# A change to a kernel

A Trainium2 kernel in raw Bass. Each change is traced through the code before it is run; then its result is given, and at the end why.

## The inputs

From the reference program:

~~~python
kernel_name = 'mk_rec_standalone_d1_rec_r8_748985'
_drawn_inputs = setup_inputs
def setup_inputs(seed: int=0):
    np.random.seed(seed)
    _w = jnp.asarray
    def _rec_inputs():
        import jax
        import jax.numpy as jnp
        _rk = jax.random.key(seed)
        r_movie_id = jax.random.randint(jax.random.fold_in(_rk, 1), (2048, 1), 145, 999883, jnp.int32)
        r_target_movie_id = jax.random.randint(jax.random.fold_in(_rk, 2), (2048, 1), 238, 999973, jnp.int32)
        return (r_movie_id, r_target_movie_id)
    r_movie_id, r_target_movie_id = _rec_inputs()
    def _L0_rec_setup():
        import jax, jax.numpy as jnp
        import numpy as np
        VOCAB = 125000
        EMBED = 64
        BATCH = 1024
        NUM_SAMPLED = 1024
        NEG_INF = -1000000000.0
        def _log_uniform_expected_count(ids, num_sampled, range_max):
            idsf = ids.astype(jnp.float32)
            p = (jnp.log(idsf + 2.0) - jnp.log(idsf + 1.0)) / jnp.log(float(range_max) + 1.0)
            return -jnp.expm1(num_sampled * jnp.log1p(-p))
        key = jax.random.key(seed)
        k1, k2, k3, k4, k5, k6 = jax.random.split(key, 6)
        movie_id = jax.random.randint(k1, (BATCH, 1), 0, VOCAB, dtype=jnp.int32)
        target_movie_id = jax.random.randint(k2, (BATCH, 1), 0, VOCAB, dtype=jnp.int32)
        sampled_ids = jax.random.randint(k3, (NUM_SAMPLED,), 0, VOCAB, dtype=jnp.int32)
        front_emb = jax.random.normal(k4, (VOCAB, EMBED), dtype=jnp.float32) * 0.05
        after_emb = jax.random.normal(k5, (VOCAB, EMBED), dtype=jnp.float32) * 0.05
        after_bias = jax.random.normal(k6, (VOCAB,), dtype=jnp.float32) * 0.05
        return {'movie_id': movie_id, 'target_movie_id': target_movie_id, 'sampled_ids': sampled_ids, 'front_emb': front_emb, 'after_emb': after_emb, 'after_bias': after_bias}
    _L0_rec_all = _L0_rec_setup()
    _L0_rec_in = {k: v for k, v in _L0_rec_all.items() if k in ('sampled_ids', 'front_emb', 'after_emb', 'after_bias')}
    del _L0_rec_all
    return {'r_movie_id': r_movie_id, 'r_target_movie_id': r_target_movie_id, 'L0_rec_sampled_ids': _L0_rec_in['sampled_ids'], 'L0_rec_front_emb': _L0_rec_in['front_emb'], 'L0_rec_after_emb': _L0_rec_in['after_emb'], 'L0_rec_after_bias': _L0_rec_in['after_bias']}
def setup_inputs(seed=0):
    import zlib
    import numpy as np
    out = dict(_drawn_inputs(seed))
    spreads = {}
    factors = {'L0_rec_front_emb': 8.0, 'L0_rec_after_emb': 8.0, 'L0_rec_after_bias': 7.005}
    for name, (base, spread) in spreads.items():
        noise = np.random.default_rng([zlib.crc32(name.encode()), seed]).standard_normal(out[name].shape)
        drawn = base * np.exp(spread * noise) if base else spread * noise
        out[name] = jnp.asarray(drawn.astype(out[name].dtype))
    for name, factor in factors.items():
        out[name] = (out[name] * factor).astype(out[name].dtype)
    return out
~~~

## The kernel

This version passes the check below.

~~~python
import math
import numpy as np
import concourse.bass as bass
from concourse import mybir
from concourse.alu_op_type import AluOpType as ALU
from contextlib import ExitStack
P = 128
VOCAB = 125000
EMBED = 64
AUG = EMBED + 1
SAMPLES = 1024
BATCH = 2048
SAMPLE_TILES = SAMPLES // P
TILES = BATCH // P
NEG_INF = -1e9
BANK = 512
SLOTS = 3
QUARTERS = 4
CORR = SAMPLE_TILES + TILES
X_GROUPS = [(0, 1), (1, 2)] + [(t, t + 2) for t in range(2, TILES, 2)]
ACT_MASKS = (0, 2, 4, 6, 8, 10, 12, 13, 15)
SQRT_HALF = 0.70710677
LOG_P = (0.070376836, -0.1151461, 0.116769984)
LOG_Q = (-0.12420141, 0.14249323, -0.16668057)
LOG_R = (0.20000714, -0.24999994, 0.3333333)
LN2_LOW, LN2_HIGH = -0.00021219444, 0.6933594
def log_uniform_loss(nc, ids, sample_row, front, after, out):
    f32, f32r, i32 = mybir.dt.float32, mybir.dt.float32r, mybir.dt.int32
    ACT = mybir.ActivationFunctionType
    ctx = ExitStack()
    with ctx:
        def sb(name, shape, dt=f32):
            return ctx.enter_context(nc.sbuf_tensor(name, shape, dt))
        def sem(name):
            return ctx.enter_context(nc.semaphore(name))
        LAB = SAMPLE_TILES
        MOV = SAMPLE_TILES + TILES
        COLS = MOV + TILES
        id_cols = sb("id_cols", [P, COLS], i32)
        wrap = sb("wrap", [P, COLS])
        wrapped = sb("wrapped", [P, COLS])
        rows = sb("rows", [P, COLS], i32)
        label = sb("label", [P, TILES])
        neg_label = sb("neg_label", [P, TILES])
        sample_ids = sb("sample_ids", [P, SAMPLES], i32)
        ident = sb("ident", [P, P])
        big = sb("big", [P, 1])
        ln_big = sb("ln_big", [P, 1])
        w_rows = sb("w_rows", [P, SAMPLE_TILES, AUG])
        x_rows = sb("x_rows", [P, TILES, AUG])
        t_rows = sb("t_rows", [P, TILES, AUG])
        wT_high = sb("wT_high", [P, SAMPLES], f32r)
        wT_low = sb("wT_low", [P, SAMPLES], f32r)
        xT = sb("xT", [P, BATCH], f32r)
        b_cols = sb("b_cols", [P, SAMPLE_TILES])
        b_split = sb("b_split", [P, SAMPLE_TILES, 2], f32r)
        b_parts = sb("b_parts", [P, SAMPLES], f32r)
        ones = sb("ones", [P, P], f32r)
        masks = sb("masks", [P, TILES, SAMPLES])
        prod = sb("prod", [P, TILES, AUG])
        arg = sb("arg", [P, 2 * CORR])
        expo_i = sb("expo_i", [P, 2 * CORR], i32)
        mant_i = sb("mant_i", [P, 2 * CORR], i32)
        small = sb("small", [P, 2 * CORR])
        expo = sb("expo", [P, 2 * CORR])
        mant_small = sb("mant_small", [P, 2 * CORR])
        r = sb("r", [P, 2 * CORR])
        r2 = sb("r2", [P, 2 * CORR])
        r3 = sb("r3", [P, 2 * CORR])
        poly = sb("poly", [P, 2 * CORR])
        poly_q = sb("poly_q", [P, 2 * CORR])
        poly_r = sb("poly_r", [P, 2 * CORR])
        half = sb("half", [P, 2 * CORR])
        logs = sb("logs", [P, 2 * CORR])
        diff = sb("diff", [P, CORR])
        tries = sb("tries", [P, CORR])
        series = sb("series", [P, CORR])
        exp_tries = sb("exp_tries", [P, CORR])
        is_small = sb("is_small", [P, CORR], i32)
        count = sb("count", [P, CORR])
        below = sb("below", [P, CORR])
        log_count = sb("log_count", [P, CORR])
        lowest = sb("lowest", [P, 2, TILES])
        sums = sb("sums", [P, TILES])
        dots = sb("dots", [P, TILES])
        floor = sb("floor", [P, TILES])
        shifted = sb("shifted", [P, 2, TILES])
        weights = sb("weights", [P, 2, TILES])
        total = sb("total", [P, TILES])
        log_total = sb("log_total", [P, TILES])
        loss = sb("loss", [P, TILES])
        psum = ctx.enter_context(nc.psum_tensor("psum", [P, 8, BANK], f32))
        def logits(t):
            return psum[:, 2 * (t % SLOTS):2 * (t % SLOTS) + 2, :].rearrange("p a n -> p (a n)")
        def x_bank(g):
            return 2 * SLOTS + g % 2
        def x_arrived(g):
            a, b = X_GROUPS[g]
            return 16 * (b - a)
        def x_cols(g):
            a, b = X_GROUPS[g]
            return slice(a * P, b * P)
        def group_of(t):
            return t if t < 2 else t // 2 + 1
        def w_cols(q):
            return slice(2 * q * P, (2 * q + 2) * P)
        ids_in = sem("ids_in")
        row_in = sem("row_in")
        rows_ok = sem("rows_ok")
        consts_ok = sem("consts_ok")
        ident_zero = sem("ident_zero")
        ident_ok = sem("ident_ok")
        labels_ok = sem("labels_ok")
        w_in = [sem(f"w_in{q}") for q in range(QUARTERS)]
        x_in = [sem(f"x_in{g}") for g in range(len(X_GROUPS))]
        t_in = [sem(f"t_in{t}") for t in range(TILES)]
        step = sem("step")
        tries_ok = sem("tries_ok")
        exp_tries_ok = sem("exp_tries_ok")
        count_ok = sem("count_ok")
        log_count_ok = sem("log_count_ok")
        w_turned = sem("w_turned")
        wT_high_ok = sem("wT_high_ok")
        wT_low_ok = sem("wT_low_ok")
        b_split_ok = sem("b_split_ok")
        b_turned = sem("b_turned")
        b_parts_ok = sem("b_parts_ok")
        x_turned = sem("x_turned")
        x_high_ok = sem("x_high_ok")
        xT_ok = sem("xT_ok")
        logits_ok = sem("logits_ok")
        act_square = sem("act_square")
        act_mask = sem("act_mask")
        dve_mask = sem("dve_mask")
        lowest_ok = sem("lowest_ok")
        exp_ok = sem("exp_ok")
        dot_ok = sem("dot_ok")
        shifted_ok = sem("shifted_ok")
        weights_ok = sem("weights_ok")
        total_ok = sem("total_ok")
        log_ok = sem("log_ok")
        loss_ok = sem("loss_ok")
        out_ok = sem("out_ok")
        DVE_MASKS = [t for t in range(TILES) if t not in ACT_MASKS]
        block = ctx.enter_context(nc.Block())
        @block.sync
        def _(sp):
            sp.dma_start(id_cols[:, :], ids).then_inc(ids_in, 16)
            sp.dma_start(sample_ids[:, :], sample_row.rearrange("(a n) -> a n", a=1).to_broadcast([P, SAMPLES])
                         ).then_inc(row_in, 16)
            sp.wait_ge(loss_ok, 1)
            sp.dma_start(out.rearrange("(p t) -> p t", t=TILES), loss[:, :]).then_inc(out_ok, 16)
            sp.wait_ge(out_ok, 16)
        @block.gpsimd
        def _(pool):
            pool.memset(ident[:, :], 0.0).then_inc(ident_zero, 1)
            pool.memset(x_rows[:, :, EMBED], 1.0).then_inc(consts_ok, 1)
            pool.memset(ones[:, :].bitcast(f32), 1.0).then_inc(consts_ok, 1)
            pool.memset(b_parts[:, :].bitcast(f32), 0.0).then_inc(consts_ok, 1)
            pool.wait_ge(ident_zero, 1)
            pool.affine_select(out=ident[:, :], in_=ident[:, :], compare_op=ALU.not_equal, fill=1.0,
                               base=0, pattern=[[-1, P]], channel_multiplier=1).then_inc(ident_ok, 1)
            def gather(dst, table, col):
                return pool.indirect_dma_start(dst, None, table,
                                               bass.IndirectOffsetOnAxis(ap=rows[:, col:col + 1], axis=0))
            pool.wait_ge(rows_ok, 1)
            for j in range(SAMPLE_TILES):
                gather(w_rows[:, j, :], after, j).then_inc(w_in[j // 2], 16)
            for g in range(len(X_GROUPS)):
                if g >= 4:
                    for t in (2 * g - 8, 2 * g - 7):
                        gather(t_rows[:, t, :], after, LAB + t).then_inc(t_in[t], 16)
                for t in range(*X_GROUPS[g]):
                    gather(x_rows[:, t, 0:EMBED], front, MOV + t).then_inc(x_in[g], 16)
            for t in range(2 * len(X_GROUPS) - 8, TILES):
                gather(t_rows[:, t, :], after, LAB + t).then_inc(t_in[t], 16)
        @block.tensor
        def _(pe):
            pe.wait_ge(ident_ok, 1)
            pe.wait_ge(consts_ok, 3)
            def turn_w(q):
                pe.wait_ge(w_in[q], 32)
                for i in range(2):
                    m = nc.tensor.transpose(psum[0:EMBED, q, i * P:(i + 1) * P], w_rows[:, 2 * q + i, 0:EMBED],
                                            ident[:, :])
                m.then_inc(w_turned, 1)
            def turn_b(h):
                for i in range(4):
                    m = nc.tensor.transpose(psum[0:2, 4 + h, i * P:(i + 1) * P],
                                            b_split[:, 4 * h + i, :].bitcast(f32), ident[:, :])
                m.then_inc(b_turned, 1)
            def turn_x(g):
                pe.wait_ge(x_in[g], x_arrived(g))
                if g >= 2:
                    pe.wait_ge(xT_ok, g - 1)
                for i, t in enumerate(range(*X_GROUPS[g])):
                    m = nc.tensor.transpose(psum[0:EMBED, x_bank(g), i * P:(i + 1) * P], x_rows[:, t, 0:EMBED],
                                            ident[:, :])
                m.then_inc(x_turned, 1)
            def keep_busy(n):
                for _ in range(n):
                    nc.tensor.matmul(psum[:, 7, :], ones[:, :], ones[:, 0:1].to_broadcast([P, BANK]),
                                     start=True, stop=True)
            for q in range(QUARTERS):
                turn_w(q)
                keep_busy((2, 4, 4, 0)[q])
            pe.wait_ge(b_split_ok, 1)
            turn_b(0)
            turn_b(1)
            keep_busy(1)
            turn_x(0)
            turn_x(1)
            def score(t):
                if t >= SLOTS:
                    pe.wait_ge(exp_ok, t - SLOTS + 1)
                x = xT[:, t * P:(t + 1) * P]
                for h in range(2):
                    part = slice(h * BANK, (h + 1) * BANK)
                    o = psum[:, 2 * (t % SLOTS) + h, :]
                    nc.tensor.matmul(o, x, wT_high[:, part], start=True, stop=False)
                    nc.tensor.matmul(o, x, wT_low[:, part], start=False, stop=False)
                    m = nc.tensor.matmul(o, ones[:, :], b_parts[:, part], start=False, stop=True)
                m.then_inc(logits_ok, 1)
            pe.wait_ge(wT_low_ok, QUARTERS)
            pe.wait_ge(b_parts_ok, 2)
            for t in range(TILES):
                if t % 2 == 0 and 2 <= t < TILES - 2:
                    turn_x(group_of(t + 2))
                pe.wait_ge(xT_ok, group_of(t) + 1)
                score(t)
                if t == 0:
                    turn_x(group_of(2))
        @block.scalar
        def _(act):
            nc.scalar.preload_act_table_set("natural_log_exp_and_others")
            def square(t):
                nc.scalar.activation(masks[:, t, :], sample_ids[:, :], ACT.Square,
                                     bias=neg_label[:, t:t + 1], scale=1.0).then_inc(act_square, 1)
            def hit(t):
                act.wait_ge(act_square, ACT_MASKS.index(t) + 1)
                nc.scalar.activation(masks[:, t, :], masks[:, t, :], ACT.Exp, bias=ln_big[:, 0:1],
                                     scale=-256.0).then_inc(act_mask, 1)
            def raise_w(q):
                act.wait_ge(w_turned, q + 1)
                nc.scalar.copy(wT_high[0:EMBED, w_cols(q)], psum[0:EMBED, q, 0:2 * P])
                nc.scalar.copy(wT_high[EMBED:, w_cols(q)], psum[0:EMBED, q, 0:2 * P]).then_inc(wT_high_ok, 1)
            def copy_b(h):
                act.wait_ge(b_turned, h + 1)
                nc.scalar.copy(b_parts[0:2, h * BANK:(h + 1) * BANK], psum[0:2, 4 + h, :]).then_inc(b_parts_ok, 1)
            def raise_x(g):
                act.wait_ge(x_turned, g + 1)
                n = x_cols(g).stop - x_cols(g).start
                nc.scalar.mul(xT[0:EMBED, x_cols(g)], psum[0:EMBED, x_bank(g), 0:n], -1.0).then_inc(x_high_ok, 1)
            def exps(t):
                act.wait_ge(lowest_ok, t + 1)
                nc.scalar.activation(logits(t), logits(t), ACT.Exp, bias=lowest[:, 0, t:t + 1], scale=-1.0,
                                     accum_out=sums[:, t:t + 1]).then_inc(exp_ok, 1)
            act.wait_ge(consts_ok, 3)
            act.wait_ge(row_in, 16)
            act.wait_ge(labels_ok, 1)
            square(0)
            hit(0)
            square(2)
            raise_w(0)
            hit(2)
            act.wait_ge(tries_ok, 1)
            nc.scalar.activation(exp_tries[:, :], tries[:, :], ACT.Exp, scale=-1.0).then_inc(exp_tries_ok, 1)
            raise_w(1)
            square(4)
            raise_w(2)
            act.wait_ge(count_ok, 1)
            nc.scalar.activation(log_count[:, :], count[:, :], ACT.Ln).then_inc(log_count_ok, 1)
            hit(4)
            raise_w(3)
            copy_b(0)
            copy_b(1)
            raise_x(0)
            raise_x(1)
            square(6)
            hit(6)
            raise_x(2)
            square(8)
            between = {0: (hit, 8), 1: (hit, 10), 2: (square, 12), 3: (square, 13), 4: (hit, 13),
                       5: (square, 15), 6: (hit, 15)}
            behind = {0: (square, 10), 2: (hit, 12)}
            for u in range(TILES // 2):
                exps(2 * u)
                if 2 * u + 4 < TILES:
                    raise_x(group_of(2 * u + 4))
                if u in between:
                    make, t = between[u]
                    make(t)
                exps(2 * u + 1)
                if u in behind:
                    make, t = behind[u]
                    make(t)
            act.wait_ge(shifted_ok, 1)
            nc.scalar.activation(weights[:, :, :], shifted[:, :, :], ACT.Exp).then_inc(weights_ok, 1)
            act.wait_ge(total_ok, 1)
            nc.scalar.activation(log_total[:, :], total[:, :], ACT.Ln).then_inc(log_ok, 1)
        @block.vector
        def _(dve):
            V = nc.vector
            linked = [0]
            def link(ins):
                linked[0] += 1
                ins.then_inc(step, 1)
                dve.wait_ge(step, linked[0])
            def make_mask(t):
                V.scalar_tensor_tensor(masks[:, t, :], sample_ids[:, :], label[:, t:t + 1],
                                       big[:, 0:1].to_broadcast([P, SAMPLES]), ALU.is_equal,
                                       ALU.mult).then_inc(dve_mask, 1)
            def lower_w(q):
                dve.wait_ge(wT_high_ok, q + 1)
                for half_rows in (slice(0, EMBED), slice(EMBED, P)):
                    m = V.tensor_tensor(wT_low[half_rows, w_cols(q)], psum[0:EMBED, q, 0:2 * P],
                                        wT_high[0:EMBED, w_cols(q)].bitcast(f32), ALU.subtract)
                m.then_inc(wT_low_ok, 1)
            def lower_x(g):
                dve.wait_ge(x_high_ok, g + 1)
                n = x_cols(g).stop - x_cols(g).start
                V.scalar_tensor_tensor(xT[EMBED:, x_cols(g)], psum[0:EMBED, x_bank(g), 0:n], -1.0,
                                       xT[0:EMBED, x_cols(g)].bitcast(f32), ALU.mult, ALU.subtract).then_inc(xT_ok, 1)
            dve.wait_ge(ids_in, 16)
            V.tensor_scalar(wrap[:, :], id_cols[:, :], 0.0, float(VOCAB), ALU.is_lt, ALU.mult)
            link(V.tensor_scalar(wrapped[:, :], id_cols[:, :], float(-VOCAB), float(VOCAB - 1), ALU.max, ALU.min))
            V.tensor_tensor(rows[:, :], wrapped[:, :], wrap[:, :], ALU.add).then_inc(rows_ok, 1)
            V.memset(big[:, :], -NEG_INF)
            V.memset(ln_big[:, :], math.log(-NEG_INF))
            V.tensor_scalar(label[:, :], id_cols[:, LAB:MOV], 1.0, None, ALU.mult)
            V.tensor_scalar(neg_label[:, :], id_cols[:, LAB:MOV], -1.0, None, ALU.mult).then_inc(labels_ok, 1)
            V.tensor_scalar(below[:, :], id_cols[:, 0:CORR], 0.0, 3e38, ALU.min, ALU.mult)
            V.tensor_scalar(arg[:, 0:CORR], id_cols[:, 0:CORR], 1.0, None, ALU.add)
            link(V.tensor_scalar(arg[:, CORR:], id_cols[:, 0:CORR], 2.0, None, ALU.add))
            bits = arg[:, :].bitcast(i32)
            V.tensor_scalar(expo_i[:, :], bits, 23, None, ALU.logical_shift_right)
            link(V.tensor_scalar(mant_i[:, :], bits, 0x7fffff, 0x3f000000, ALU.bitwise_and, ALU.bitwise_or))
            m = mant_i[:, :].bitcast(f32)
            V.tensor_scalar(small[:, :], m, SQRT_HALF, None, ALU.is_lt)
            link(V.scalar_tensor_tensor(mant_small[:, :], m, SQRT_HALF, m, ALU.is_lt, ALU.mult))
            V.scalar_tensor_tensor(expo[:, :], expo_i[:, :], 126.0, small[:, :], ALU.subtract, ALU.subtract)
            link(V.scalar_tensor_tensor(r[:, :], m, 1.0, mant_small[:, :], ALU.subtract, ALU.add))
            V.tensor_scalar(poly[:, :], r[:, :], LOG_P[0], LOG_P[1], ALU.mult, ALU.add)
            V.tensor_scalar(poly_q[:, :], r[:, :], LOG_Q[0], LOG_Q[1], ALU.mult, ALU.add)
            V.tensor_scalar(poly_r[:, :], r[:, :], LOG_R[0], LOG_R[1], ALU.mult, ALU.add)
            link(V.tensor_tensor(r2[:, :], r[:, :], r[:, :], ALU.mult))
            V.tensor_tensor(poly[:, :], poly[:, :], r[:, :], ALU.mult)
            V.tensor_tensor(poly_q[:, :], poly_q[:, :], r[:, :], ALU.mult)
            V.tensor_tensor(poly_r[:, :], poly_r[:, :], r[:, :], ALU.mult)
            V.scalar_tensor_tensor(half[:, :], r2[:, :], -0.5, r[:, :], ALU.mult, ALU.add)
            link(V.tensor_tensor(r3[:, :], r2[:, :], r[:, :], ALU.mult))
            link(V.scalar_tensor_tensor(poly[:, :], poly[:, :], LOG_P[2], r3[:, :], ALU.add, ALU.mult))
            link(V.scalar_tensor_tensor(poly[:, :], poly_q[:, :], LOG_Q[2], poly[:, :], ALU.add, ALU.add))
            link(V.tensor_tensor(poly[:, :], poly[:, :], r3[:, :], ALU.mult))
            link(V.scalar_tensor_tensor(poly[:, :], poly_r[:, :], LOG_R[2], poly[:, :], ALU.add, ALU.add))
            link(V.tensor_tensor(poly[:, :], poly[:, :], r3[:, :], ALU.mult))
            link(V.scalar_tensor_tensor(poly[:, :], expo[:, :], LN2_LOW, poly[:, :], ALU.mult, ALU.add))
            link(V.tensor_tensor(half[:, :], half[:, :], poly[:, :], ALU.add))
            link(V.scalar_tensor_tensor(logs[:, :], expo[:, :], LN2_HIGH, half[:, :], ALU.mult, ALU.add))
            link(V.tensor_tensor(diff[:, :], logs[:, CORR:], logs[:, 0:CORR], ALU.subtract))
            log_range = math.log(VOCAB + 1.0)
            c = [SAMPLES / (n * log_range ** n) for n in range(1, 6)]
            link(V.tensor_scalar(tries[:, :], diff[:, :], c[4], c[3], ALU.mult, ALU.add))
            link(V.tensor_tensor(tries[:, :], tries[:, :], diff[:, :], ALU.mult))
            for n in (2, 1, 0):
                link(V.scalar_tensor_tensor(tries[:, :], tries[:, :], c[n], diff[:, :], ALU.add, ALU.mult))
            e = [(-1.0) ** n / math.factorial(n + 1) for n in range(7)]
            V.tensor_scalar(is_small[:, :], tries[:, :], 0.5, None, ALU.is_lt).then_inc(tries_ok, 1)
            link(V.tensor_scalar(series[:, :], tries[:, :], e[6], e[5], ALU.mult, ALU.add))
            link(V.tensor_tensor(series[:, :], series[:, :], tries[:, :], ALU.mult))
            for n in (4, 3, 2, 1, 0):
                link(V.scalar_tensor_tensor(series[:, :], series[:, :], e[n], tries[:, :], ALU.add, ALU.mult))
            dve.wait_ge(exp_tries_ok, 1)
            link(V.tensor_scalar(count[:, :], exp_tries[:, :], -1.0, 1.0, ALU.mult, ALU.add))
            link(V.copy_predicated(count[:, :], is_small[:, :], series[:, :]))
            V.tensor_tensor(count[:, :], count[:, :], below[:, :], ALU.add).then_inc(count_ok, 1)
            lower_w(0)
            lower_w(1)
            lower_w(2)
            for q in range(QUARTERS):
                dve.wait_ge(w_in[q], 32)
            dve.wait_ge(log_count_ok, 1)
            link(V.tensor_tensor(b_cols[:, :], log_count[:, 0:SAMPLE_TILES], w_rows[:, :, EMBED], ALU.subtract))
            link(V.tensor_copy(b_split[:, :, 0], b_cols[:, :]))
            V.tensor_tensor(b_split[:, :, 1], b_cols[:, :], b_split[:, :, 0].bitcast(f32),
                            ALU.subtract).then_inc(b_split_ok, 1)
            dve.wait_ge(row_in, 16)
            make_mask(DVE_MASKS[0])
            lower_w(3)
            lower_x(0)
            lower_x(1)
            make_mask(DVE_MASKS[1])
            def mask_and_reduce(t):
                dve.wait_ge(logits_ok, t + 1)
                if t in ACT_MASKS:
                    dve.wait_ge(act_mask, ACT_MASKS.index(t) + 1)
                else:
                    dve.wait_ge(dve_mask, DVE_MASKS.index(t) + 1)
                V.tensor_tensor_reduce(out=logits(t), in0=logits(t), in1=masks[:, t, :],
                                       scale=1.0, scalar=3e38, op0=ALU.add, op1=ALU.min,
                                       accum_out=lowest[:, 0, t:t + 1]).then_inc(lowest_ok, 1)
            def dot(t):
                g = group_of(t)
                dve.wait_ge(x_in[g], x_arrived(g))
                dve.wait_ge(t_in[t], 16)
                V.tensor_tensor_reduce(out=prod[:, t, :], in0=x_rows[:, t, :], in1=t_rows[:, t, :],
                                       scale=1.0, scalar=0.0, op0=ALU.mult, op1=ALU.add,
                                       accum_out=dots[:, t:t + 1]).then_inc(dot_ok, 1)
            dots_done = 0
            dve.wait_ge(consts_ok, 3)
            for t in range(TILES):
                mask_and_reduce(t)
                if t == 0:
                    lower_x(group_of(2))
                if t % 2 and t + 3 < TILES:
                    lower_x(group_of(t + 3))
                if t % 2 == 0 and t // 2 + 2 < len(DVE_MASKS):
                    make_mask(DVE_MASKS[t // 2 + 2])
                for _ in range(0 if t == 0 else 2 if t == TILES - 2 else 1):
                    dot(dots_done)
                    dots_done += 1
            dve.wait_ge(dot_ok, TILES)
            link(V.tensor_tensor(lowest[:, 1, :], log_count[:, SAMPLE_TILES:], dots[:, :], ALU.subtract))
            link(V.tensor_tensor(floor[:, :], lowest[:, 0, :], lowest[:, 1, :], ALU.min))
            V.tensor_tensor(shifted[:, 0, :], floor[:, :], lowest[:, 0, :], ALU.subtract)
            V.tensor_tensor(shifted[:, 1, :], floor[:, :], lowest[:, 1, :], ALU.subtract).then_inc(shifted_ok, 1)
            dve.wait_ge(weights_ok, 1)
            dve.wait_ge(exp_ok, TILES)
            link(V.tensor_tensor(total[:, :], sums[:, :], weights[:, 0, :], ALU.mult))
            V.tensor_tensor(total[:, :], total[:, :], weights[:, 1, :], ALU.add).then_inc(total_ok, 1)
            dve.wait_ge(log_ok, 1)
            V.tensor_tensor(loss[:, :], log_total[:, :], shifted[:, 1, :], ALU.subtract).then_inc(loss_ok, 1)
def kernel(**inputs):
    import concourse.bacc as bacc
    from concourse.bass_utils import run_bass_kernel_spmd as run
    nc = bacc.Bacc("TRN2", target_bir_lowering=False, num_devices=1)
    got = {k: np.asarray(v) for k, v in inputs.items()}
    sampled = got["L0_rec_sampled_ids"]
    arrays = {
        "ids": np.concatenate([sampled.reshape(SAMPLE_TILES, P).T, got["r_target_movie_id"].reshape(P, TILES),
                               got["r_movie_id"].reshape(P, TILES)], axis=1),
        "sample_row": sampled,
        "front": got["L0_rec_front_emb"],
        "after": np.concatenate([got["L0_rec_after_emb"], got["L0_rec_after_bias"].reshape(VOCAB, 1)], axis=1),
    }
    arrays = {k: np.ascontiguousarray(a) for k, a in arrays.items()}
    args = [nc.dram_tensor(k, a.shape, mybir.dt.from_np(a.dtype), kind="ExternalInput").ap()
            for k, a in arrays.items()]
    out = nc.dram_tensor("out", (BATCH,), mybir.dt.float32, kind="ExternalOutput").ap()
    log_uniform_loss(nc, *args, out)
    return run(nc, [arrays], core_ids=[0]).results[0]["out"]
~~~

## The check

Each version is built for the chip and then run in the instruction-level simulator with its race detector on. The run must end, and the outputs must be finite and agree with the reference within bounds. A version can fail by a data race, a semaphore race, a deadlock, NaN or inf, wrong values, a read of memory that it has not written, or a refusal by the build. The simulator fills memory that was never written with NaN and refuses most reads of bytes that still belong to an earlier tile.

## Change 1, to the kernel above

~~~diff
--- before.py
+++ after.py
@@ -17,8 +17,10 @@
 SLOTS = 3
 QUARTERS = 4
 CORR = SAMPLE_TILES + TILES
+SPREAD = P * (CORR + TILES)
 X_GROUPS = [(0, 1), (1, 2)] + [(t, t + 2) for t in range(2, TILES, 2)]
-ACT_MASKS = (0, 2, 4, 6, 8, 10, 12, 13, 15)
+ACT_MASKS = (0, 1, 2, 3, 6, 9, 12, 15)
+DOT = 4
 SQRT_HALF = 0.70710677
 LOG_P = (0.070376836, -0.1151461, 0.116769984)
 LOG_Q = (-0.12420141, 0.14249323, -0.16668057)
@@ -37,6 +39,7 @@
         MOV = SAMPLE_TILES + TILES
         COLS = MOV + TILES
         id_cols = sb("id_cols", [P, COLS], i32)
+        limits = sb("limits", [P, COLS], i32)
         wrap = sb("wrap", [P, COLS])
         wrapped = sb("wrapped", [P, COLS])
         rows = sb("rows", [P, COLS], i32)
@@ -44,7 +47,6 @@
         neg_label = sb("neg_label", [P, TILES])
         sample_ids = sb("sample_ids", [P, SAMPLES], i32)
         ident = sb("ident", [P, P])
-        big = sb("big", [P, 1])
         ln_big = sb("ln_big", [P, 1])
         w_rows = sb("w_rows", [P, SAMPLE_TILES, AUG])
         x_rows = sb("x_rows", [P, TILES, AUG])
@@ -80,14 +82,15 @@
         count = sb("count", [P, CORR])
         below = sb("below", [P, CORR])
         log_count = sb("log_count", [P, CORR])
-        lowest = sb("lowest", [P, 2, TILES])
+        lowest = sb("lowest", [P, TILES])
         sums = sb("sums", [P, TILES])
+        log_sums = sb("log_sums", [P, TILES])
+        base = sb("base", [P, TILES])
         dots = sb("dots", [P, TILES])
-        floor = sb("floor", [P, TILES])
-        shifted = sb("shifted", [P, 2, TILES])
-        weights = sb("weights", [P, 2, TILES])
-        total = sb("total", [P, TILES])
-        log_total = sb("log_total", [P, TILES])
+        gap = sb("gap", [P, TILES])
+        neg_gap = sb("neg_gap", [P, TILES])
+        ratio = sb("ratio", [P, TILES])
+        rest = sb("rest", [P, TILES])
         loss = sb("loss", [P, TILES])
         psum = ctx.enter_context(nc.psum_tensor("psum", [P, 8, BANK], f32))
         def logits(t):
@@ -106,14 +109,16 @@
             return slice(2 * q * P, (2 * q + 2) * P)
         ids_in = sem("ids_in")
         row_in = sem("row_in")
+        limits_ok = sem("limits_ok")
         rows_ok = sem("rows_ok")
-        consts_ok = sem("consts_ok")
+        pool_consts_ok = sem("pool_consts_ok")
+        dve_consts_ok = sem("dve_consts_ok")
         ident_zero = sem("ident_zero")
         ident_ok = sem("ident_ok")
         labels_ok = sem("labels_ok")
         w_in = [sem(f"w_in{q}") for q in range(QUARTERS)]
         x_in = [sem(f"x_in{g}") for g in range(len(X_GROUPS))]
-        t_in = [sem(f"t_in{t}") for t in range(TILES)]
+        t_in = [sem(f"t_in{k}") for k in range(TILES // DOT)]
         step = sem("step")
         tries_ok = sem("tries_ok")
         exp_tries_ok = sem("exp_tries_ok")
@@ -124,7 +129,8 @@
         wT_low_ok = sem("wT_low_ok")
         b_split_ok = sem("b_split_ok")
         b_turned = sem("b_turned")
-        b_parts_ok = sem("b_parts_ok")
+        b_low_ok = sem("b_low_ok")
+        b_high_ok = sem("b_high_ok")
         x_turned = sem("x_turned")
         x_high_ok = sem("x_high_ok")
         xT_ok = sem("xT_ok")
@@ -134,11 +140,11 @@
         dve_mask = sem("dve_mask")
         lowest_ok = sem("lowest_ok")
         exp_ok = sem("exp_ok")
-        dot_ok = sem("dot_ok")
-        shifted_ok = sem("shifted_ok")
-        weights_ok = sem("weights_ok")
-        total_ok = sem("total_ok")
-        log_ok = sem("log_ok")
+        log_sums_ok = sem("log_sums_ok")
+        prod_ok = sem("prod_ok")
+        neg_gap_ok = sem("neg_gap_ok")
+        ratio_ok = sem("ratio_ok")
+        rest_ok = sem("rest_ok")
         loss_ok = sem("loss_ok")
         out_ok = sem("out_ok")
         DVE_MASKS = [t for t in range(TILES) if t not in ACT_MASKS]
@@ -153,10 +159,9 @@
             sp.wait_ge(out_ok, 16)
         @block.gpsimd
         def _(pool):
+            pool.iota(limits[:, :], pattern=[[P, COLS]], base=VOCAB - 1, channel_multiplier=1).then_inc(limits_ok, 1)
             pool.memset(ident[:, :], 0.0).then_inc(ident_zero, 1)
-            pool.memset(x_rows[:, :, EMBED], 1.0).then_inc(consts_ok, 1)
-            pool.memset(ones[:, :].bitcast(f32), 1.0).then_inc(consts_ok, 1)
-            pool.memset(b_parts[:, :].bitcast(f32), 0.0).then_inc(consts_ok, 1)
+            pool.memset(x_rows[:, :, EMBED], 1.0).then_inc(pool_consts_ok, 1)
             pool.wait_ge(ident_zero, 1)
             pool.affine_select(out=ident[:, :], in_=ident[:, :], compare_op=ALU.not_equal, fill=1.0,
                                base=0, pattern=[[-1, P]], channel_multiplier=1).then_inc(ident_ok, 1)
@@ -167,27 +172,26 @@
             for j in range(SAMPLE_TILES):
                 gather(w_rows[:, j, :], after, j).then_inc(w_in[j // 2], 16)
             for g in range(len(X_GROUPS)):
-                if g >= 4:
-                    for t in (2 * g - 8, 2 * g - 7):
-                        gather(t_rows[:, t, :], after, LAB + t).then_inc(t_in[t], 16)
                 for t in range(*X_GROUPS[g]):
                     gather(x_rows[:, t, 0:EMBED], front, MOV + t).then_inc(x_in[g], 16)
-            for t in range(2 * len(X_GROUPS) - 8, TILES):
-                gather(t_rows[:, t, :], after, LAB + t).then_inc(t_in[t], 16)
+            for t in range(TILES):
+                gather(t_rows[:, t, :], after, LAB + t).then_inc(t_in[t // DOT], 16)
         @block.tensor
         def _(pe):
             pe.wait_ge(ident_ok, 1)
-            pe.wait_ge(consts_ok, 3)
+            pe.wait_ge(dve_consts_ok, 1)
             def turn_w(q):
                 pe.wait_ge(w_in[q], 32)
                 for i in range(2):
                     m = nc.tensor.transpose(psum[0:EMBED, q, i * P:(i + 1) * P], w_rows[:, 2 * q + i, 0:EMBED],
                                             ident[:, :])
                 m.then_inc(w_turned, 1)
-            def turn_b(h):
-                for i in range(4):
-                    m = nc.tensor.transpose(psum[0:2, 4 + h, i * P:(i + 1) * P],
-                                            b_split[:, 4 * h + i, :].bitcast(f32), ident[:, :])
+            def turn_b(q):
+                pe.wait_ge(b_split_ok, q + 1)
+                for i in range(2):
+                    j = 2 * (q % 2) + i
+                    m = nc.tensor.transpose(psum[0:2, 4 + q // 2, j * P:(j + 1) * P],
+                                            b_split[:, 2 * q + i, :].bitcast(f32), ident[:, :])
                 m.then_inc(b_turned, 1)
             def turn_x(g):
                 pe.wait_ge(x_in[g], x_arrived(g))
@@ -201,34 +205,39 @@
                 for _ in range(n):
                     nc.tensor.matmul(psum[:, 7, :], ones[:, :], ones[:, 0:1].to_broadcast([P, BANK]),
                                      start=True, stop=True)
-            for q in range(QUARTERS):
-                turn_w(q)
-                keep_busy((2, 4, 4, 0)[q])
-            pe.wait_ge(b_split_ok, 1)
-            turn_b(0)
-            turn_b(1)
-            keep_busy(1)
-            turn_x(0)
-            turn_x(1)
             def score(t):
                 if t >= SLOTS:
                     pe.wait_ge(exp_ok, t - SLOTS + 1)
                 x = xT[:, t * P:(t + 1) * P]
                 for h in range(2):
+                    if t == 0:
+                        pe.wait_ge(wT_low_ok, 2 * h + 2)
+                        pe.wait_ge((b_low_ok, b_high_ok)[h], 1)
                     part = slice(h * BANK, (h + 1) * BANK)
                     o = psum[:, 2 * (t % SLOTS) + h, :]
                     nc.tensor.matmul(o, x, wT_high[:, part], start=True, stop=False)
                     nc.tensor.matmul(o, x, wT_low[:, part], start=False, stop=False)
                     m = nc.tensor.matmul(o, ones[:, :], b_parts[:, part], start=False, stop=True)
                 m.then_inc(logits_ok, 1)
-            pe.wait_ge(wT_low_ok, QUARTERS)
-            pe.wait_ge(b_parts_ok, 2)
+            turn_w(0)
+            keep_busy(2)
+            turn_w(1)
+            keep_busy(4)
+            turn_w(2)
+            turn_b(0)
+            turn_b(1)
+            keep_busy(3)
+            turn_w(3)
+            turn_b(2)
+            turn_b(3)
+            turn_x(0)
             for t in range(TILES):
                 if t % 2 == 0 and 2 <= t < TILES - 2:
                     turn_x(group_of(t + 2))
                 pe.wait_ge(xT_ok, group_of(t) + 1)
                 score(t)
                 if t == 0:
+                    turn_x(1)
                     turn_x(group_of(2))
         @block.scalar
         def _(act):
@@ -242,62 +251,54 @@
                                      scale=-256.0).then_inc(act_mask, 1)
             def raise_w(q):
                 act.wait_ge(w_turned, q + 1)
-                nc.scalar.copy(wT_high[0:EMBED, w_cols(q)], psum[0:EMBED, q, 0:2 * P])
+                nc.scalar.copy(wT_high[0:EMBED, w_cols(q)], psum[0:EMBED, q, 0:2 * P]).then_inc(wT_high_ok, 1)
                 nc.scalar.copy(wT_high[EMBED:, w_cols(q)], psum[0:EMBED, q, 0:2 * P]).then_inc(wT_high_ok, 1)
-            def copy_b(h):
-                act.wait_ge(b_turned, h + 1)
-                nc.scalar.copy(b_parts[0:2, h * BANK:(h + 1) * BANK], psum[0:2, 4 + h, :]).then_inc(b_parts_ok, 1)
             def raise_x(g):
                 act.wait_ge(x_turned, g + 1)
                 n = x_cols(g).stop - x_cols(g).start
                 nc.scalar.mul(xT[0:EMBED, x_cols(g)], psum[0:EMBED, x_bank(g), 0:n], -1.0).then_inc(x_high_ok, 1)
             def exps(t):
                 act.wait_ge(lowest_ok, t + 1)
-                nc.scalar.activation(logits(t), logits(t), ACT.Exp, bias=lowest[:, 0, t:t + 1], scale=-1.0,
+                nc.scalar.activation(logits(t), logits(t), ACT.Exp, bias=lowest[:, t:t + 1], scale=-1.0,
                                      accum_out=sums[:, t:t + 1]).then_inc(exp_ok, 1)
-            act.wait_ge(consts_ok, 3)
             act.wait_ge(row_in, 16)
             act.wait_ge(labels_ok, 1)
             square(0)
             hit(0)
-            square(2)
+            square(1)
             raise_w(0)
-            hit(2)
+            hit(1)
             act.wait_ge(tries_ok, 1)
             nc.scalar.activation(exp_tries[:, :], tries[:, :], ACT.Exp, scale=-1.0).then_inc(exp_tries_ok, 1)
             raise_w(1)
-            square(4)
-            raise_w(2)
             act.wait_ge(count_ok, 1)
             nc.scalar.activation(log_count[:, :], count[:, :], ACT.Ln).then_inc(log_count_ok, 1)
-            hit(4)
+            square(2)
+            raise_w(2)
+            act.wait_ge(b_turned, 2)
+            nc.scalar.copy(b_parts[0:2, 0:BANK], psum[0:2, 4, :]).then_inc(b_low_ok, 1)
+            hit(2)
             raise_w(3)
-            copy_b(0)
-            copy_b(1)
             raise_x(0)
             raise_x(1)
-            square(6)
-            hit(6)
             raise_x(2)
-            square(8)
-            between = {0: (hit, 8), 1: (hit, 10), 2: (square, 12), 3: (square, 13), 4: (hit, 13),
-                       5: (square, 15), 6: (hit, 15)}
-            behind = {0: (square, 10), 2: (hit, 12)}
-            for u in range(TILES // 2):
-                exps(2 * u)
-                if 2 * u + 4 < TILES:
-                    raise_x(group_of(2 * u + 4))
-                if u in between:
-                    make, t = between[u]
-                    make(t)
-                exps(2 * u + 1)
-                if u in behind:
-                    make, t = behind[u]
-                    make(t)
-            act.wait_ge(shifted_ok, 1)
-            nc.scalar.activation(weights[:, :, :], shifted[:, :, :], ACT.Exp).then_inc(weights_ok, 1)
-            act.wait_ge(total_ok, 1)
-            nc.scalar.activation(log_total[:, :], total[:, :], ACT.Ln).then_inc(log_ok, 1)
+            square(3)
+            hit(3)
+            between = {0: (square, 6), 1: (hit, 6), 3: (square, 9), 4: (hit, 9), 6: (square, 12), 7: (hit, 12),
+                       9: (square, 15), 10: (hit, 15)}
+            for t in range(TILES):
+                exps(t)
+                if t % 2 == 0 and t + 4 < TILES:
+                    raise_x(group_of(t + 4))
+                if t in between:
+                    make, u = between[t]
+                    make(u)
+            act.wait_ge(exp_ok, TILES)
+            nc.scalar.activation(log_sums[:, :], sums[:, :], ACT.Ln).then_inc(log_sums_ok, 1)
+            act.wait_ge(neg_gap_ok, 1)
+            nc.scalar.activation(ratio[:, :], neg_gap[:, :], ACT.Exp).then_inc(ratio_ok, 1)
+            act.wait_ge(ratio_ok, 1)
+            nc.scalar.activation(rest[:, :], ratio[:, :], ACT.Ln, bias=1.0).then_inc(rest_ok, 1)
         @block.vector
         def _(dve):
             V = nc.vector
@@ -307,26 +308,34 @@
                 ins.then_inc(step, 1)
                 dve.wait_ge(step, linked[0])
             def make_mask(t):
-                V.scalar_tensor_tensor(masks[:, t, :], sample_ids[:, :], label[:, t:t + 1],
-                                       big[:, 0:1].to_broadcast([P, SAMPLES]), ALU.is_equal,
-                                       ALU.mult).then_inc(dve_mask, 1)
+                V.tensor_scalar(masks[:, t, :], sample_ids[:, :], label[:, t:t + 1], -NEG_INF, ALU.is_equal,
+                                ALU.mult).then_inc(dve_mask, 1)
             def lower_w(q):
-                dve.wait_ge(wT_high_ok, q + 1)
-                for half_rows in (slice(0, EMBED), slice(EMBED, P)):
+                for i, half_rows in enumerate((slice(0, EMBED), slice(EMBED, P))):
+                    dve.wait_ge(wT_high_ok, 2 * q + i + 1)
                     m = V.tensor_tensor(wT_low[half_rows, w_cols(q)], psum[0:EMBED, q, 0:2 * P],
-                                        wT_high[0:EMBED, w_cols(q)].bitcast(f32), ALU.subtract)
+                                        wT_high[half_rows, w_cols(q)].bitcast(f32), ALU.subtract)
                 m.then_inc(wT_low_ok, 1)
+            def split_b(q):
+                dve.wait_ge(w_in[q], 32)
+                pair = slice(2 * q, 2 * q + 2)
+                link(V.tensor_tensor(b_cols[:, pair], log_count[:, pair], w_rows[:, pair, EMBED], ALU.subtract))
+                link(V.tensor_copy(b_split[:, pair, 0], b_cols[:, pair]))
+                V.tensor_tensor(b_split[:, pair, 1], b_cols[:, pair], b_split[:, pair, 0].bitcast(f32),
+                                ALU.subtract).then_inc(b_split_ok, 1)
             def lower_x(g):
                 dve.wait_ge(x_high_ok, g + 1)
                 n = x_cols(g).stop - x_cols(g).start
                 V.scalar_tensor_tensor(xT[EMBED:, x_cols(g)], psum[0:EMBED, x_bank(g), 0:n], -1.0,
                                        xT[0:EMBED, x_cols(g)].bitcast(f32), ALU.mult, ALU.subtract).then_inc(xT_ok, 1)
+            V.memset(b_parts[:, :].bitcast(f32), 0.0)
+            V.memset(ones[:, :].bitcast(f32), 1.0).then_inc(dve_consts_ok, 1)
+            V.memset(ln_big[:, :], math.log(-NEG_INF))
+            dve.wait_ge(limits_ok, 1)
             dve.wait_ge(ids_in, 16)
             V.tensor_scalar(wrap[:, :], id_cols[:, :], 0.0, float(VOCAB), ALU.is_lt, ALU.mult)
-            link(V.tensor_scalar(wrapped[:, :], id_cols[:, :], float(-VOCAB), float(VOCAB - 1), ALU.max, ALU.min))
+            link(V.scalar_tensor_tensor(wrapped[:, :], id_cols[:, :], float(-VOCAB), limits[:, :], ALU.max, ALU.min))
             V.tensor_tensor(rows[:, :], wrapped[:, :], wrap[:, :], ALU.add).then_inc(rows_ok, 1)
-            V.memset(big[:, :], -NEG_INF)
-            V.memset(ln_big[:, :], math.log(-NEG_INF))
             V.tensor_scalar(label[:, :], id_cols[:, LAB:MOV], 1.0, None, ALU.mult)
             V.tensor_scalar(neg_label[:, :], id_cols[:, LAB:MOV], -1.0, None, ALU.mult).then_inc(labels_ok, 1)
             V.tensor_scalar(below[:, :], id_cols[:, 0:CORR], 0.0, 3e38, ALU.min, ALU.mult)
@@ -376,20 +385,20 @@
             V.tensor_tensor(count[:, :], count[:, :], below[:, :], ALU.add).then_inc(count_ok, 1)
             lower_w(0)
             lower_w(1)
-            lower_w(2)
-            for q in range(QUARTERS):
-                dve.wait_ge(w_in[q], 32)
             dve.wait_ge(log_count_ok, 1)
-            link(V.tensor_tensor(b_cols[:, :], log_count[:, 0:SAMPLE_TILES], w_rows[:, :, EMBED], ALU.subtract))
-            link(V.tensor_copy(b_split[:, :, 0], b_cols[:, :]))
-            V.tensor_tensor(b_split[:, :, 1], b_cols[:, :], b_split[:, :, 0].bitcast(f32),
-                            ALU.subtract).then_inc(b_split_ok, 1)
+            split_b(0)
+            split_b(1)
             dve.wait_ge(row_in, 16)
             make_mask(DVE_MASKS[0])
+            lower_w(2)
+            split_b(2)
+            make_mask(DVE_MASKS[1])
+            split_b(3)
+            dve.wait_ge(b_turned, QUARTERS)
+            V.tensor_copy(b_parts[0:2, BANK:], psum[0:2, 5, :]).then_inc(b_high_ok, 1)
             lower_w(3)
             lower_x(0)
             lower_x(1)
-            make_mask(DVE_MASKS[1])
             def mask_and_reduce(t):
                 dve.wait_ge(logits_ok, t + 1)
                 if t in ACT_MASKS:
@@ -398,38 +407,39 @@
                     dve.wait_ge(dve_mask, DVE_MASKS.index(t) + 1)
                 V.tensor_tensor_reduce(out=logits(t), in0=logits(t), in1=masks[:, t, :],
                                        scale=1.0, scalar=3e38, op0=ALU.add, op1=ALU.min,
-                                       accum_out=lowest[:, 0, t:t + 1]).then_inc(lowest_ok, 1)
-            def dot(t):
-                g = group_of(t)
-                dve.wait_ge(x_in[g], x_arrived(g))
-                dve.wait_ge(t_in[t], 16)
-                V.tensor_tensor_reduce(out=prod[:, t, :], in0=x_rows[:, t, :], in1=t_rows[:, t, :],
-                                       scale=1.0, scalar=0.0, op0=ALU.mult, op1=ALU.add,
-                                       accum_out=dots[:, t:t + 1]).then_inc(dot_ok, 1)
-            dots_done = 0
-            dve.wait_ge(consts_ok, 3)
+                                       accum_out=lowest[:, t:t + 1]).then_inc(lowest_ok, 1)
+            def dot(k):
+                tiles = slice(DOT * k, DOT * (k + 1))
+                dve.wait_ge(x_in[group_of(DOT * k + DOT - 1)], x_arrived(group_of(DOT * k + DOT - 1)))
+                dve.wait_ge(x_in[group_of(DOT * k + 1)], x_arrived(group_of(DOT * k + 1)))
+                dve.wait_ge(x_in[group_of(DOT * k)], x_arrived(group_of(DOT * k)))
+                dve.wait_ge(t_in[k], 16 * DOT)
+                V.tensor_tensor(prod[:, tiles, :], x_rows[:, tiles, :], t_rows[:, tiles, :],
+                                ALU.mult).then_inc(prod_ok, 1)
+                dve.wait_ge(prod_ok, k + 1)
+                V.tensor_reduce(dots[:, tiles], prod[:, tiles, :], mybir.AxisListType.X, ALU.add)
+            masks_made = 2
+            dve.wait_ge(pool_consts_ok, 1)
             for t in range(TILES):
                 mask_and_reduce(t)
                 if t == 0:
                     lower_x(group_of(2))
                 if t % 2 and t + 3 < TILES:
                     lower_x(group_of(t + 3))
-                if t % 2 == 0 and t // 2 + 2 < len(DVE_MASKS):
-                    make_mask(DVE_MASKS[t // 2 + 2])
-                for _ in range(0 if t == 0 else 2 if t == TILES - 2 else 1):
-                    dot(dots_done)
-                    dots_done += 1
-            dve.wait_ge(dot_ok, TILES)
-            link(V.tensor_tensor(lowest[:, 1, :], log_count[:, SAMPLE_TILES:], dots[:, :], ALU.subtract))
-            link(V.tensor_tensor(floor[:, :], lowest[:, 0, :], lowest[:, 1, :], ALU.min))
-            V.tensor_tensor(shifted[:, 0, :], floor[:, :], lowest[:, 0, :], ALU.subtract)
-            V.tensor_tensor(shifted[:, 1, :], floor[:, :], lowest[:, 1, :], ALU.subtract).then_inc(shifted_ok, 1)
-            dve.wait_ge(weights_ok, 1)
-            dve.wait_ge(exp_ok, TILES)
-            link(V.tensor_tensor(total[:, :], sums[:, :], weights[:, 0, :], ALU.mult))
-            V.tensor_tensor(total[:, :], total[:, :], weights[:, 1, :], ALU.add).then_inc(total_ok, 1)
-            dve.wait_ge(log_ok, 1)
-            V.tensor_tensor(loss[:, :], log_total[:, :], shifted[:, 1, :], ALU.subtract).then_inc(loss_ok, 1)
+                if masks_made < len(DVE_MASKS) and t % 3 != 2:
+                    make_mask(DVE_MASKS[masks_made])
+                    masks_made += 1
+                if t in (11, 13, 15):
+                    dot((t - 11) // 2)
+            dve.wait_ge(log_sums_ok, 1)
+            link(V.tensor_tensor(base[:, :], log_sums[:, :], lowest[:, :], ALU.subtract))
+            link(V.tensor_tensor(base[:, :], base[:, :], log_count[:, SAMPLE_TILES:], ALU.add))
+            dot(3)
+            link(V.tensor_tensor(gap[:, :], base[:, :], dots[:, :], ALU.subtract))
+            V.scalar_tensor_tensor(neg_gap[:, :], gap[:, :], -1.0, gap[:, :], ALU.mult, ALU.min
+                                   ).then_inc(neg_gap_ok, 1)
+            dve.wait_ge(rest_ok, 1)
+            V.scalar_tensor_tensor(loss[:, :], gap[:, :], 0.0, rest[:, :], ALU.max, ALU.add).then_inc(loss_ok, 1)
 def kernel(**inputs):
     import concourse.bacc as bacc
     from concourse.bass_utils import run_bass_kernel_spmd as run
@@ -443,6 +453,8 @@
         "front": got["L0_rec_front_emb"],
         "after": np.concatenate([got["L0_rec_after_emb"], got["L0_rec_after_bias"].reshape(VOCAB, 1)], axis=1),
     }
+    for k in ("front", "after"):
+        arrays[k] = np.concatenate([arrays[k], np.repeat(arrays[k][-1:], SPREAD, axis=0)])
     arrays = {k: np.ascontiguousarray(a) for k, a in arrays.items()}
     args = [nc.dram_tensor(k, a.shape, mybir.dt.from_np(a.dtype), kind="ExternalInput").ap()
             for k, a in arrays.items()]
~~~

### Trace

1. The hunks, in order.
- Constants: `SPREAD`, `DOT = 4`, and a new `ACT_MASKS` of eight tiles.
- SBUF: adds `limits`, `log_sums`, `base`, `gap`, `neg_gap`, `ratio`, `rest`. `lowest` becomes [P, TILES]. `big`, `floor`, `shifted`, `weights`, `total`, `log_total` go.
- Semaphores: `consts_ok` splits between pool and DVE, `t_in` becomes four, `b_parts_ok` splits into low and high, and the tail semaphores are new.
- Pool: iota added, two memsets moved to DVE, t gathers placed last.
- PE: `turn_b` by quarter (banks 4, 5), `turn_x(1)` after `score(0)` (bank 7), waits moved inside `score(0)`.
- ACT: both `raise_w` copies increment `wT_high_ok`, b copy is low half only, new mask schedule, new tail.
- DVE: `make_mask` is a tensor_scalar, `lower_w` waits per half, `split_b`, batched `dot(k)`, new tail.
- Host: both tables padded by `SPREAD` rows.

2. Are gathers in bounds? `limits` is 124999 + p + 128·c with c up to 39, so at most 124999 + 127 + 4992 = 130118. Tables hold 125000 + 128·40 = 130120 rows. The padding repeats the last row, so a clamped id fetches the same data. Values stay below 2^24, exact in fp32. `limits_ok` is awaited before the read. In bounds, right values.

3. Constants. DVE memsets `b_parts`, then `ones` with `dve_consts_ok`, which PE awaits. `ln_big` is written before `labels_ok`, which ACT awaits. ACT's write of `b_parts[0:2, 0:BANK]` comes after `labels_ok` too. DVE's copy into the high half follows many `link` waits. `x_rows[:, :, EMBED]` is covered by `pool_consts_ok` before any dot. All written before read.

4. Mask schedule. DVE_MASKS = 4, 5, 7, 8, 10, 11, 13, 14. Tiles 4 and 5 are made before the loop; then t = 0, 1, 3, 4, 6, 7 make 7, 8, 10, 11, 13, 14. ACT: squares and hits run 0, 1, 2, 3 before the loop, then 6 (t=0/1), 9 (3/4), 12 (6/7), 15 (9/10). `ACT_MASKS.index` order matches; each is done before its reduce must wait on a later exps. No cycle there.

5. Could PE, ACT and DVE lock at the start? DVE `split_b(0)` needs `log_count_ok`, given by ACT after `raise_w(1)`. PE `turn_b(0)`, `turn_b(1)` follow `turn_w(2)`; ACT waits `b_turned` 2 after `raise_w(2)`. DVE `lower_w(2)` needs 6 of `wT_high_ok`, given. `split_b(3)` comes before its wait for `b_turned` 4, and PE's `turn_w(3)` only needs `w_in[3]`. ACT's `raise_x(1)` waits `x_turned` 2, issued after `score(0)`, which needs `xT_ok` 1 from `lower_x(0)` and `wT_low_ok` 4, both earlier on DVE. Middle trip: ACT after `exps(0)` waits for `x_turned` 4, from PE at t=2, which needs `x_in[3]`, `xT_ok` 2 and `score(1)`. Last: `raise_x` for t=10 is group 8, lowered at t=11, before `score(14)`. It advances.

6. PSUM reuse. `score(0)` h=0 writes bank 0 after `wT_low_ok` 2, h=1 bank 1 after 4. `score(2)` takes banks 4 and 5 after `b_low_ok` and `b_high_ok`. `turn_b(2)` writes bank 5 while ACT may read bank 4, a different bank. Bank 7 busy matmuls precede `turn_x(1)` on PE. PE writes are guarded.

7. Does the per-half wait of `lower_w` let two engines meet in a bank? ACT's first copy of quarter q reads `psum[0:EMBED, q, 0:2 * P]` and increments to 2q+1. DVE then passes `dve.wait_ge(wT_high_ok, 2 * q + i + 1)` with i=0 and reads the same `psum[0:EMBED, q, 0:2 * P]`. ACT's second copy, `wT_high[EMBED:, ...]`, reads the same bank and the same two quadrants, with nothing ordering it against DVE. Before, only the second copy incremented, so both had finished. The Trainium skill's PSUM page says ScalarE-read with VectorE-read on one bank × quadrant raises the collision, reads against reads included. For q = 2 or 3, where DVE may already be waiting, the overlap is real. The data-range view alone shows no conflict, only the bank view does.

8. `split_b` links `b_cols` and `b_split[..., 0]`, and PE awaits `b_split_ok` q+1. The pair slices are disjoint. Sound.

9. Dots. `dot(k)`: groups for k=0 are 2, 1, 0; for k=1 are 4, 3, 3; `t_in[k]` is awaited at 64, its full total. `prod` is awaited by `prod_ok` k+1. The closing `V.tensor_reduce(dots[:, tiles], ...)` carries no increment. For k = 0, 1, 2 the later links on `base` come after it on the in-order engine, and cover it. For `dot(3)` the very next instruction is `link(V.tensor_tensor(gap[:, :], base[:, :], dots[:, :], ALU.subtract))`. Is there a wait between? The `base` links are both before `dot(3)`, and the `prod_ok` wait sits before the reduce. The link on `gap` waits only after `gap` itself. So `dots[:, 12:16]` is written and read back to back on DVE with nothing between. The removed `dve.wait_ge(dot_ok, TILES)` had ordered exactly this pair.

10. Does queue order suffice? The Trainium skill's Vector page says the DRAIN does not make a same-engine read-after-write safe and reports stale reads without a semaphore. Every other such pair in the printed DVE code has a wait. This holds on every schedule, since no increment exists at all.

11. Tail otherwise. The true logit is dots − log_count; `base` = log(sums) − lowest + log_count, and gap subtracts dots, so loss = max(gap, 0) + ln(1 + exp(−|gap|)). `neg_gap` = min(−gap, gap) follows the link. ACT waits `exp_ok` 16, `neg_gap_ok`, `ratio_ok`. The formula is right. The operands of `make_mask` and the reduces look legal; SBUF growth is small.

12. Weighing: the missing wait between the `dot(3)` reduce and `gap` is certain and unordered. The ACT/DVE read overlap in bank q is earlier in time but rests on timing and on read-read bank tracking. Both are the same kind of fault. The forecast is a data race report, most surely on `dots`.

Verdict before the run: it fails with a data race (chance of passing: 5 in 100).

### Result

The version failed with a data race.

~~~text
PsumBankConflict: PSUM bank conflict (core 0): DVE READ(psum) and the earlier Activation READ(psum) both use PSUM bank 1, partitions 0-31, and nothing orders them: the earlier instruction is Activation instruction #9 and engine DVE is only synchronized with Activation instructions through #8.
Prior Instruction I-403 : ACT TensorCopy out=[dt.float32r@wT_high_set+65792:[[1024, 64], [1, 256]]] in=[dt.float32@psum_set+512:[[4096, 64], [1, 256]]]  update:S[wT_high_ok]++1
Current Instruction I-579 : DVE TensorTensor wait:S[wT_high_ok]>=3 out=[dt.float32r@wT_low_set+256:[[1024, 64], [1, 256]]] in=[dt.float32@psum_set+512:[[4096, 64], [1, 256]], dt.float32@wT_high_set+256:[[1024, 64], [1, 256]]] op=AluOpType.subtract 
~~~

## Trying a fix

Step 7 found it, here at q = 1: I-403, Activation #9, is `raise_w(1)`'s second copy from bank 1; I-579 waits only for `wT_high_ok` >= 3. Both halves need 4. Step 9's same slip, the unwaited `dots` reduce before `gap`, is mended with `link`.

~~~diff
--- before.py
+++ after.py
@@ -312,6 +312,6 @@
                                 ALU.mult).then_inc(dve_mask, 1)
             def lower_w(q):
-                for i, half_rows in enumerate((slice(0, EMBED), slice(EMBED, P))):
-                    dve.wait_ge(wT_high_ok, 2 * q + i + 1)
+                dve.wait_ge(wT_high_ok, 2 * q + 2)
+                for half_rows in (slice(0, EMBED), slice(EMBED, P)):
                     m = V.tensor_tensor(wT_low[half_rows, w_cols(q)], psum[0:EMBED, q, 0:2 * P],
                                         wT_high[half_rows, w_cols(q)].bitcast(f32), ALU.subtract)
@@ -418,5 +418,5 @@
                                 ALU.mult).then_inc(prod_ok, 1)
                 dve.wait_ge(prod_ok, k + 1)
-                V.tensor_reduce(dots[:, tiles], prod[:, tiles, :], mybir.AxisListType.X, ALU.add)
+                link(V.tensor_reduce(dots[:, tiles], prod[:, tiles, :], mybir.AxisListType.X, ALU.add))
             masks_made = 2
             dve.wait_ge(pool_consts_ok, 1)
~~~

Count 2q + 2 covers both copies of quarter q, so DVE enters bank q after ACT has left it. ACT reaches 8 without waiting for the matching `lower_w`, so no cycle arises. The linked reduce completes before `gap` reads `dots`; its increment joins DVE's own running `step` count. Some risk remains of a fault in the new tail or mask schedule that the early stop hid. Chance of passing: 86 in 100.

The patched version passed the check.

The run confirms that the two edits together pass the check; the patched version was not run on a chip. The wait for both copies cures the bank fault, and gives up the change's overlap of DVE's first subtraction with ACT's second copy. `link` on the reduce closes the read of `dots` in the code, but no run tested that edit alone. For k = 0, 1 and 2 it adds a wait that the later links made unnecessary.

## Why change 1 failed

The deciding rule, in the check and on the Trainium skill's PSUM page, is that two engines may not use one bank and quadrant unordered, reads included. Before the change only the second copy incremented `wT_high_ok`, so the wait for `q + 1` covered both. That page measured collisions and wrong read data for overlapping ScalarE and VectorE reads, so a chip is exposed when the two overlap (not run).

The trace in hindsight. The forecast of a data race was right. Step 7 decided it.

Step 7, "with nothing ordering it against DVE", is false for q = 0: DVE waits for `exp_tries_ok`, which follows both copies of `raise_w(0)`. Its "For q = 2 or 3" leaves out the reported case, q = 1.

Step 12, "most surely on `dots`", is false: the report names PSUM bank 1. Its "rests on timing" is false of the check, which reports missing order.

The missing wait on `dots` stands in the failing code, but no message reports it. The patched version mends it together with the bank fault, so its pass does not show what the check would have said of `dots` alone.

To carry over. When a completion increment is moved or added to the first of several instructions on one engine that read or write one PSUM bank and quadrant, check that another engine that uses the same bank and quadrant next is ordered after the last of them, since two reads there also conflict.
